# A change to a kernel

A Trainium2 kernel in raw Bass. Each change is traced through the code before it is run; then its result is given, and at the end why.

## The inputs

From the reference program:

~~~python
kernel_name = 'mk_adj_resnorm_d4_adj_64_10cda7'
~~~

The reference program's inputs, by name, type and shape:

~~~text
x: float32 [4096, 64]
adj: float32 [4096, 4096]
L0_gnn_weight: float32 [4, 64, 64]
L1_gnn_W_gat: float32 [64, 64]
L1_gnn_a_gat: float32 [128, 1]
L1_gnn_w_ih_e: float32 [192, 128]
L1_gnn_w_hh_e: float32 [192, 64]
L1_gnn_b_ih_e: float32 [192]
L1_gnn_b_hh_e: float32 [192]
L1_gnn_w_ih_n: float32 [192, 64]
L1_gnn_w_hh_n: float32 [192, 64]
L1_gnn_b_ih_n: float32 [192]
L1_gnn_b_hh_n: float32 [192]
L2_gnn_weight: float32 [64, 64]
L2_gnn_bias: float32 [64]
L3_gnn_weight: float32 [64, 64]
L3_gnn_bias: float32 [64]
~~~

## The kernel

This version passes the check below. Parts that the changes do not touch are left out, as marked.

~~~python
from contextlib import ExitStack
import numpy as np
import concourse.bass as bass
from concourse import mybir
ALU = mybir.AluOpType
ACT = mybir.ActivationFunctionType
AX_X = mybir.AxisListType.X
F32 = mybir.dt.float32
BF16 = mybir.dt.bfloat16
I16 = mybir.dt.int16
U8 = mybir.dt.uint8
P = 128
N = 4096
F = 64
NB = N // P
QC = 1024
NQ = N // QC
GB = 4
NS = NB // GB
HALF = 512
CB = QC // P
# ... lines 22 to 33 left out
DIST_SCALE = 2.0 ** -2
# ... lines 35 to 37 left out
FAR = 2.0 ** 40
def adjacency_stack(nc, adjT, x, xT, cheb_w, gatWT, gat_a2, wieT, wheT, bie, bhe, winT, whnT, bin_, bhn,
                    w2, b2, w3, b3, out):
    adj_slots = adjT.rearrange("(g k p) (q c) -> p g k q c", k=GB, p=P, c=QC)
    codes_dram = nc.dram_tensor("codes", [SLOTS, 2, P, GB * HALF], U8, kind="Internal").ap()
    ctx = ExitStack()
    with ctx:
# ... lines 45 to 48 left out
        ps = ctx.enter_context(nc.psum_tensor("ps", [P, 8, HALF], F32))
        WORK = 26 * 1024
        ring = sb("ring", [P, RING, GB, QC])
        X = sb("X", [P, NB, F])
# ... lines 53 to 55 left out
        turn_in = sb("turn_in", [P, QC])
# ... lines 57 to 59 left out
        stats = sb("stats", [P, 10, NB])
# ... lines 61 to 99 left out
        sets = [carve(2 * GB * QC // 2) for _ in range(2)]
# ... lines 101 to 105 left out
        row_sum = carve(NQ * QC).rearrange("p (q c) -> p q c", c=QC)
        count_in = carve(QC)
        spare = work[:, WORK - 2 * GB * QC:WORK].rearrange("p (r k c) -> p r k c", r=2, k=GB)
        assert at[0] <= WORK - 2 * GB * QC
        more_words = carve(2 * 2 * QC // 2, 0)
        less_words = carve(2 * 2 * QC // 2)
        negs_words = carve(2 * 2 * QC)
# ... lines 113 to 117 left out
        weighted_in = carve(QC)
        hT = carve(QC)[0:F + 1, :]
# ... lines 120 to 126 left out
        decay_rooms = [work[:, WORK - 2 * QC:WORK], ring[:, 1, 0:2, :].rearrange("p k c -> p (k c)"), more_words, less_words]
# ... lines 128 to 131 left out
        MOVE = 96
        U_COLS = 128
        KD = F + 5
        ROWS = 96
        fold_hi = carve(4 * HALF, 0).rearrange("p (i c) -> p i c", c=HALF)
        aggT = carve(N // 2)
        angles = carve(3 * QC).rearrange("p (u c) -> p u c", u=3)
        fold_odd = carve(8 * HALF).rearrange("p (i c) -> p i c", c=HALF)
        assert at[0] == 11 * QC
# ... lines 141 to 143 left out
        UT = dist_region[0:ROWS, :]
        signs_w = dist_region[MOVE:MOVE + 3, 0:N // 2].bitcast(BF16)
        signs_m = dist_region[MOVE:MOVE + 3, N // 2:N].bitcast(BF16)
        VT = carve(N)[0:ROWS, :]
        logs = [stage_words[:], carve(QC), turn_in[:]]
# ... lines 149 to 153 left out
        sums2_in = [turn_in[:]] * 3 + [x_moved_words[:, 0:QC]]
# ... lines 155 to 161 left out
        def own_blocks(slot, s):
            first = slot[:, 0, s * GB * P:(s * GB + 1) * P]
            return bass.AP(first.tensor, first.offset, [first.ap[0], (QC + P, GB), (1, P)])
        UNITS = NQ * (NQ + 1) // 2 * CB
        TURN_OF = (0, 1, 4, 5, 2, 3, 6, 7)
        class Unit:
            def __init__(self, n, J, I, k):
                self.n, self.J, self.I, self.k = n, J, I, k if J == I else TURN_OF[k]
                k = self.k
                self.off = J != I
                self.rows = J * CB + k
                self.log = logs[n % 3]
                self.angle = angles[:, n % 3, :]
                self.banks = 2 * (n % 2)
        off_left = [(J, I, k) for I in range(NQ) for J in range(I) for k in range(CB)]
        own_left = [(I, I, k) for I in range(NQ) for k in range(CB)]
        units, off_units, own_units = [], [], []
        for five in range(UNITS // 5):
            for kind in "OODOD" if five < UNITS // 5 - 1 else "OOODD":
                left, stream = (off_left, off_units) if kind == "O" else (own_left, own_units)
                u = Unit(len(units), *left.pop(0))
                u.place = len(stream)
                stream.append(u)
                units.append(u)
        for stream in (off_units, own_units):
            for u, before, after in zip(stream, [None] + stream, stream[1:] + [None]):
                u.first = not before or before.I != u.I
                u.last = not after or after.I != u.I
        ends = [u for u in units if u.last]
        for stream in (off_units, own_units):
            done = 0
            for u in stream:
                u.kept_before = done
                if u.last:
                    done = ends.index(u) + 1
        for u in units:
            u.sums = 4 if u.off else 5
            u.edges = ring[:, 0, u.place % 4, :] if u.off else ring[:, 1, u.place % 2, :]
        for u in off_units:
            u.offs = u.place
            u.quad = u.place // GB
            u.cols = slice(u.place % GB * P, (u.place % GB + 1) * P)
# ... lines 204 to 212 stand in the diff
        products_end = []
        n = 0
        for quad, end in enumerate(quad_ends):
            n = max(n, end + 3, LAST_AT + 4)
            left = list(range(CB))
            while left:
                turns = sum(units[i].off for i in (n - 1, n - 2) if i < UNITS)
                room = len(left) if end == quad_ends[-1] else 3 if quad < 2 else 2 if turns == 2 else 1
                products[n] += [(quad, c) for c in left[:room]]
                left = left[room:]
                n += 1
            products_end.append(n - 1)
        def unit_at(n):
            return units[n] if 0 <= n < UNITS else None
        def off_at(n):
            u = unit_at(n)
            return u if u and u.off else None
        PAIRS = 2 * NS
        L2_TILES = [(Q, s) for part in ((0, 1, 2, 3), (4, 5), (6, 7)) for Q in (0, 1) for s in part]
        L2_TILES += [(Q, s) for Q in (2, 3) for s in range(NS)]
        def ends_at(Q):
            return L2_TILES.index((Q, NS - 1))
        SUM_AT, READ_AT, SPREAD_AT = (15, 17, 25), (17, 19, 27), (18, 20, 28)
        TURN_AT, OUT_AT = (22, 23, 30), (24, 25)
        FOLD_BANKS = (0, 2, 4, 7)
        GROUPS = ((0, 1), (2,), (3,))
        ROOT_AT, SCALE_AT = (21, 29), (22, 30)
        ACT_ONLY = 12
        def wait_for_room(eng, i):
# ... lines 242 to 323 left out
        bias_added = sem("bias_added")
        ext_steps = sem("ext_steps")
        ext_ready = sem("ext_ready")
        uv_ready = sem("uv_ready")
        ut_copied = sem("ut_copied")
        vt_copied = sem("vt_copied")
        vt_tail_copied = sem("vt_tail_copied")
        signs_copied = sem("signs_copied")
# ... lines 332 to 342 left out
        weighted = sem("weighted")
# ... lines 344 to 374 left out
        class Tile:
            def __init__(self, t):
# ... lines 377 to 386 left out
                self.banks = 4 * (self.turn % 2)
# ... lines 388 to 394 left out
        for a in tiles:
# ... lines 396 to 405 left out
            else:
                a.slot = held.index(want)
# ... lines 408 to 419 left out
        def _(sp):
# ... lines 421 to 452 left out
            for i, (Q, s) in enumerate(L2_TILES):
# ... lines 454 to 456 left out
                src = codes_dram[Q * NS + s:Q * NS + s + 1].rearrange("a h p n -> p (a h) n")
                sp.dma_start(code_in[:, r].rearrange("p h k c -> p h (k c)"), src).then_inc(code_loaded[r], 16)
            def load_off(u):
                r = u.place // 2 % 2
                b = u.J * CB + u.k
                src = adj_slots[:, b // GB:b // GB + 1, b % GB:b % GB + 2, u.I:u.I + 1, :].rearrange(
                    "p a k b c -> p (a k) (b c)")
                sp.dma_start(ring[:, 0, 2 * r:2 * r + 2], src).then_inc(edges_in[0][r], 16)
            def load_own(u):
                src = adj_slots[:, u.rows // GB:u.rows // GB + 1, u.rows % GB, u.I:u.I + 1, :].rearrange(
                    "p a b c -> p (a b c)")
                sp.dma_start(u.edges, src).then_inc(edges_in[1][u.place % 2], 16)
            def load_strip(quad):
                J, I = units[quad_ends[quad]].J, units[quad_ends[quad]].I
                for t in range(2):
                    first = t * HALF + quad % 2 * 2 * P
                    src = adj_slots[:, I * 2:(I + 1) * 2, :, J:J + 1, first:first + 2 * P].rearrange(
# ... lines 474 to 481 left out
            for u in own_units[0:2]:
# ... lines 483 to 485 left out
            turns = [(own_units[i - 2].n + 1, 0, i) for i in range(2, len(own_units))]
            turns += [(off_units[i - 3].n + 1, 1, i) for i in range(4, len(off_units), 2)]
            turns += [(quad_ends[q - 2] + 1, 2, q) for q in range(2, len(quad_ends))]
            for done, kind, i in sorted(turns):
                if kind == 0:
                    sp.wait_ge(gathered, done)
                    load_own(own_units[i])
# ... lines 493 to 499 left out
        def _(pool):
# ... lines 501 to 506 left out
                step(nc.gpsimd.affine_select(out=ap, in_=ap, compare_op=ALU.not_equal, fill=fill, base=base,
                                             pattern=[[-1, width]], channel_multiplier=1))
            step(nc.gpsimd.memset(ident[:], 0.0))
            diagonal(ident[:], 0, 1.0, P)
            step(nc.gpsimd.memset(offdiag[:], 1.0))
            diagonal(offdiag[:], 0, 0.0, P)
            step(nc.gpsimd.memset(offdiag_b[:], 1.0))
            diagonal(offdiag_b[:], 0, 0.0, P)
            step(nc.gpsimd.memset(fold[:], 0.0))
            diagonal(fold[:], 0, 1.0, F)
            diagonal(fold[:], -F, 1.0, F)
            step(nc.gpsimd.memset(minus_ones[:], -1.0))
            step(nc.gpsimd.memset(ones[:], 1.0))
            step(nc.gpsimd.memset(ones_f[:], 1.0))
            step(nc.gpsimd.memset(pick[:], 0.0))
            for i in range(4):
                step(nc.gpsimd.memset(pick[i * 32:i * 32 + 1, 0:1], 0.5))
                step(nc.gpsimd.memset(pick[i * 32:i * 32 + 1, 1:2], -0.5))
            step(nc.gpsimd.memset(w3_pick[:], -1.0 / F))
            for h in range(2):
                diagonal(w3_pick[:, h * F:(h + 1) * F], -1, 1.0 - 1.0 / F, F)
                step(nc.gpsimd.memset(w3_pick[:, (h + 1) * F - 1:(h + 1) * F], 0.0))
            step(nc.gpsimd.memset(code_bias[:], MAX_NEIGH - CODE_BIAS))
            step(nc.gpsimd.memset(later_or_self[:], -1.0))
            step(nc.gpsimd.affine_select(out=later_or_self[:], in_=later_or_self[:], compare_op=ALU.is_gt, fill=0.0,
                                         base=0, pattern=[[-1, P]], channel_multiplier=1))
            diagonal(later_or_self[:], 0, CODE_BIAS, P)
            pool.sem_inc(consts_made, 1)
            for i in range(SLOTS):
                pool.wait_ge(code_loaded[i % RING], (i // RING + 1) * 16)
# ... lines 537 to 542 stand in the diff
                nc.gpsimd.tensor_scalar(signs_w[:, cols], UT[F:F + 3, cols], -FAR / DIST_SCALE, None,
                                        ALU.mult).then_inc(last_signs_copied, 1)
                pool.wait_ge(vt_tail_copied, 4 + h)
                pool.wait_ge(last_signs_copied, 2 * h + 1)
                nc.gpsimd.tensor_copy(signs_m[:, cols], VT[F:F + 3, cols]).then_inc(last_signs_copied, 1)
                pool.wait_ge(last_signs_copied, 2 * h + 2)
            for u in units:
                pool.wait_ge(g_made, u.n + 1)
                if u.off:
                    pool.wait_ge(edges_in[0][u.place // 2 % 2], (u.place // 4 + 1) * 16)
# ... lines 553 to 558 stand in the diff
        @block.tensor
        def _(pe):
            def first(n):
                if n == 0:
                    pe.wait_ge(weights_made, 1)
                if n >= 2:
                    pe.wait_ge(first_read, n - 1)
                pe.wait_ge(xT_in[n // 2], 16)
                for c in range(8):
                    b = n * 8 + c
                    part = xT_parts[n // 2][:, b % (NB // 2) * P:(b % (NB // 2) + 1) * P]
                    mm = nc.tensor.matmul(ps[:, 4 + n % 2, c * F:(c + 1) * F], part, w_first[:], start=True, stop=True)
                mm.then_inc(first_ready, 1)
            def att_weights():
                pe.wait_ge(first_read, 4)
                nc.tensor.matmul(ps[:, 4, 0:2], gatWT_sb[:], gat_a_sb[:], start=True, stop=True)
                nc.tensor.matmul(ps[:, 4, F:2 * F], w3_pick[:], w3_sb[:], start=True, stop=True)
                nc.tensor.matmul(ps[:, 5, 0:3 * F], gatWT_sb[:], winT_sb[:], start=True, stop=True).then_inc(
                    gat_ready, 1)
            def rank(a):
                u = a.ranked % 2
                for j in range(GB):
                    k = GB - 1 - j
                    bank = (2, 3, 6, 7)[k]
                    pe.wait_ge(later_made, a.ranked * GB + j + 1)
                    if j % 2 == 0 and a.ranked:
                        pe.wait_ge(codes_made, 2 * a.ranked - 1 + j // 2)
                    nc.tensor.matmul(ps[:, bank, :], later_or_self[:], mask[:, u, k, :], start=True, stop=False)
                    mm = nc.tensor.matmul(ps[:, bank, :], minus_ones[:], later[:, u, j, :], start=False, stop=True)
                    if j % 2:
# ... lines 589 to 603 left out
            def turn(n):
                last = tiles[n * NS]
                pe.wait_ge(product_copied, 2 * (n + 1))
                for c in range(CB):
                    mm = nc.tensor.matmul(ps[:, last.banks + c // 4, (c % 4) * P:(c % 4 + 1) * P],
                                          turn_in[:, c * P:(c + 1) * P], turn_w[:, last.p, :], start=True, stop=True)
                mm.then_inc(turned, 1)
                if last.p == 1:
# ... lines 612 to 622 left out
            for a in tiles:
# ... lines 624 to 633 left out
                for pair in range(2):
                    for h in range(2):
                        start, stop = a.s == 0 and pair == 0, a.s == NS - 1 and pair == 1
                        cols = slice(h * HALF, (h + 1) * HALF)
                        for i in range(2):
                            k = 2 * pair + i
                            mm = nc.tensor.matmul(ps[i * F:(i + 1) * F, a.banks + h, :], rows_of(a, k),
                                                  a.room[:, k, cols], start=start, stop=stop)
# ... lines 642 to 694 left out
            def hidden(n, blocks):
                pe.wait_ge(sums_weighted, n + 1)
                pe.wait_ge(scores_read, n + 1)
                for c in blocks:
                    bank, cols = 5 + c % 3, slice(c * P, (c + 1) * P)
                    if c >= 3:
                        pe.wait_ge(hid_read, n * CB + c - 2)
                    nc.tensor.matmul(ps[:, bank, :], hT[:, cols], w_hid[:].rearrange("p g n -> p (g n)"),
                                     start=True, stop=True)
                    nc.tensor.matmul(ps[:, bank, 0:3 * F], turn_in[:, cols], w_edge[:], start=False, stop=True,
                                     skip_group_check=True)
                    nc.tensor.matmul(ps[:, bank, 4 * F:7 * F], weighted_in[:, cols], w_att[:], start=False, stop=True,
# ... lines 707 to 721 left out
            for q in range(NQ):
                for m in range(PAIRS):
# ... lines 724 to 742 left out
                    for i in range(2):
# ... lines 744 to 747 left out
                        for h in range(2):
                            cols = slice(h * HALF, (h + 1) * HALF)
                            if start and q:
                                pe.wait_ge(sums_copied[h], 2 * q - 1)
                            nc.tensor.matmul(ps[0:F, h, :], rows, ring[:, r, k, cols], start=start, stop=stop)
                            nc.tensor.matmul(ps[F:P, h, :], rows, negs[:, pair, i, cols], start=start, stop=stop)
                            if start and q:
                                pe.wait_ge(sums_copied[h], 2 * q)
                            for t in range(3):
                                part = parts[:, g * GB + k, t * F:(t + 1) * F]
                                nc.tensor.matmul(ps[0:F, 2 + h, :], part, more[:, pair, i, cols],
                                                 start=start and t == 0, stop=stop and t == 2)
                                mm = nc.tensor.matmul(ps[F:P, 2 + h, :], part, less[:, pair, i, cols],
                                                      start=start and t == 0, stop=stop and t == 2)
                    mm.then_inc(pair_used, 1)
            def decayed(i):
                Q, s = L2_TILES[i]
# ... lines 765 to 769 left out
                if s == 0 and Q < 2:
                    for copied in sums_copied:
                        pe.wait_ge(copied, 2 * NQ)
                if s == 0 and Q == 2:
                    pe.wait_ge(hid_read, NB)
                    pe.wait_ge(support_read, NQ)
                for k in range(GB):
                    for h in range(2):
                        w = decay[i % DECAYS][:, k, h * HALF:(h + 1) * HALF].bitcast(BF16)
                        nc.tensor.matmul(ps[:, 2 * Q + h, :], parts2[:, s * GB + k, 0:2 * F], w,
                                         start=s == 0 and k == 0, stop=False)
                for k in (0, 2):
                    for h in range(2):
                        for t in range(2):
                            w = decay[i % DECAYS][:, k + t, h * HALF:(h + 1) * HALF].bitcast(BF16)
                            mm = nc.tensor.matmul(ps[t * F:(t + 1) * F, 2 * Q + h, :],
# ... lines 786 to 788 left out
            def fold_sums(Q):
                pe.wait_ge(sum2_copied, 2 * (Q + 1))
                for c in range(CB):
                    mm = nc.tensor.matmul(ps[:, FOLD_BANKS[Q], c * F:(c + 1) * F], sums2_in[Q][:, c * P:(c + 1) * P],
# ... lines 793 to 795 left out
            def turn_nodes(n):
# ... lines 797 to 800 left out
                mm.then_inc(uv_ready, 1)
            def wait_for_copies(n):
                pe.wait_ge(ut_copied, n)
                pe.wait_ge(vt_copied, n)
                pe.wait_ge(vt_tail_copied, n)
            def turn_last_nodes(h):
# ... lines 807 to 813 left out
                mm.then_inc(uv_ready, 1)
# ... lines 815 to 830 left out
            def distances(u):
                if u.first:
                    wait_for_copies(COPIED[u.I])
                if u.n >= 2:
                    pe.wait_ge(sum_made, u.n - 1)
                for h in range(2):
                    cols = slice(u.I * QC + h * HALF, u.I * QC + (h + 1) * HALF)
                    mm = nc.tensor.matmul(ps[:, u.banks + h, :], UT[:, u.rows * P:(u.rows + 1) * P], VT[:, cols],
                                          start=True, stop=True)
                mm.then_inc(dist_ready, 1)
            def push_apart(u):
                if u.first:
                    pe.wait_ge(signs_copied, 2 * min(u.I + 1, 3))
                if u.first and u.I == 3:
                    pe.wait_ge(last_signs_copied, 4)
                pe.wait_ge(prod_made, u.n + 1)
                for h in range(2):
                    cols = slice(u.I * QC + h * HALF, u.I * QC + (h + 1) * HALF)
                    mm = nc.tensor.matmul(ps[:, u.banks + h, :], signs_w[:, u.rows * P:(u.rows + 1) * P],
                                          signs_m[:, cols], start=False, stop=True, skip_group_check=True)
                mm.then_inc(far_added, 1)
            def move_x(n):
                bank = 5 if n else 7
                if n:
                    pe.wait_ge(direct_added, [u.n for u in ends].index(MOVED_AT[n] - 3) + 1)
                else:
                    pe.wait_ge(sum2_read, NQ)
                if n >= 2:
                    wait_for_copies(COPIED[n])
                for c in range(CB):
                    b = n * CB + c
                    mm = nc.tensor.matmul(ps[:, bank, c * F:(c + 1) * F], UT[0:F, b * P:(b + 1) * P], w3_sb[:],
                                          start=True, stop=True)
                mm.then_inc(moved_made, 1)
            def turn_g(u, h):
                if h == 0:
                    pe.wait_ge(g_made, u.n + 1)
                if u.offs or h:
                    pe.wait_ge(mirror_weighted, 2 * u.offs + h)
                else:
                    pe.wait_ge(sum2_copied, 2 * NQ)
                for c in range(GB):
                    mm = nc.tensor.transpose(ps[:, 6, c * P:(c + 1) * P],
                                             u.angle[:, (h * GB + c) * P:(h * GB + c + 1) * P], ident[:])
                mm.then_inc(g_turned, 1)
            def gather(u):
                pe.wait_ge(weighted, u.n + 1)
# ... lines 878 to 884 stand in the diff
                    pe.wait_ge(moved_kept, u.I + 1)
                for h in range(2):
                    mm = nc.tensor.matmul(ps[h * F:(h + 1) * F, u.sums, :], points[:, u.rows, :],
                                          u.edges[:, h * HALF:(h + 1) * HALF], start=u.first, stop=u.last)
                mm.then_inc(gathered, 1)
            def mirror_products(quad, c):
                u = units[quad_ends[quad]]
                if c == 0:
                    pe.wait_ge(points_made, 2 * (u.I + 1))
                    pe.wait_ge(mirror_weighted, 2 * GB * (quad + 1))
                    if quad:
                        pe.wait_ge(mirror_added, quad)
                    else:
                        wait_for_copies(COPIED[3])
                for t in range(2):
                    mm = nc.tensor.matmul(ps[t * F:(t + 1) * F, 7, 0:2 * P], points[:, u.I * CB + c, :],
                                          folded[quad % 2][c // 4][:, c % 4, t * 2 * P:(t + 1) * 2 * P],
                                          start=c == 0, stop=c == CB - 1)
                if c == CB - 1:
                    mm.then_inc(mirrored, 1)
            for i in range(12, SLOTS - 1):
                decayed(i)
                if i in SUM_AT:
                    fold_sums(SUM_AT.index(i))
                if i in TURN_AT:
                    turn_nodes(TURN_AT.index(i))
                if i == SLOTS - 3:
                    distances(units[0])
            for n in range(LAST_PERIOD):
                if unit_at(n):
# ... lines 915 to 925 left out
                if n in MOVED_AT:
                    move_x(MOVED_AT.index(n))
# ... lines 928 to 936 left out
            for n in range(NQ):
                for j in range(GB):
                    for h in range(2):
                        cols = slice(n * HALF + j * P, n * HALF + (j + 1) * P)
                        mm = nc.tensor.matmul(ps[:, 2 * n + h, j * P:(j + 1) * P], aggT[h * F:(h + 1) * F, cols],
                                              spread[h * F:(h + 1) * F, :], start=True, stop=True)
                mm.then_inc(agg_turned, 1)
        def copy_product(act, n):
            last = tiles[n * NS]
# ... lines 946 to 948 left out
            nc.scalar.activation(turn_in[:, HALF:QC], ps[:, last.banks + 1, :], ACT.Copy).then_inc(product_copied, 1)
# ... lines 950 to 966 left out
        def _(act):
# ... lines 968 to 1033 left out
            def copy_sums(n):
# ... lines 1035 to 1037 left out
                nc.scalar.activation(weighted_in[:, HALF:QC], ps[:, 1, :], ACT.Copy).then_inc(sums_copied[1], 1)
                nc.scalar.activation(turn_in[:, HALF:QC], ps[:, 3, :], ACT.Copy).then_inc(sums_copied[1], 1)
# ... lines 1040 to 1108 left out
                    if q >= 2 and m == 9:
                        copy_rows(q - 2)
                    if q and m == 10:
                        read_hidden(q - 1, range(4))
                    if q >= 2 and m == 11:
                        read_supports(q - 2)
                        part2(q - 2, 0)
                    if q and m == 11:
                        read_hidden(q - 1, range(4, CB))
                    if q >= 2 and m == 13:
                        part2(q - 2, 1)
                    if q and m == 15:
                        new_state(q - 1)
                    if q >= 2 and m == 15:
                        part2(q - 2, 2)
                    if q == NQ - 1 and m in (12, 14):
                        make_decays((m - 12) // 2)
            def copy_sums2(Q):
                act.wait_ge(decay_used, ends_at(Q) + 1)
                if Q:
                    act.wait_ge(sum2_turned, Q)
                else:
                    act.wait_ge(hid_ready, NB)
                nc.scalar.activation(sums2_in[Q][:, HALF:QC], ps[:, 2 * Q + 1, :], ACT.Copy).then_inc(sum2_copied, 1)
            def root2(g):
                quarters_in = GROUPS[g]
                blocks = slice(quarters_in[0] * CB, (quarters_in[-1] + 1) * CB)
                act.wait_ge(var_made[2], quarters_in[-1] + 1)
                nc.scalar.activation(stats[:, 4, blocks], stats[:, 3, blocks], ACT.Ln).then_inc(root2_made, 1)
                act.wait_ge(root2_made, 2 * g + 1)
# ... lines 1139 to 1150 stand in the diff
            copy_sums(3)
            copy_h(3)
            make_decays(2)
            make_decays(3)
            exps(3)
            make_decays(4)
            make_decays(5)
            root1(2)
            act.preload_act_table_set("exp_and_others")
            copy_rows(2)
            read_hidden(3, range(4))
            read_supports(2)
            part2(2, 0)
            read_hidden(3, range(4, CB))
            make_decays(6)
            part2(2, 1)
            new_state(3)
            make_decays(7)
            part2(2, 2)
            make_decays(8)
            make_decays(9)
            root1(3)
            act.preload_act_table_set("natural_log_exp_and_others")
            make_decays(10)
            copy_rows(3)
            read_supports(3)
            part2(3, 0)
            make_decays(11)
            part2(3, 1)
            make_decays(12)
            part2(3, 2)
            make_decays(13)
            for i in range(14, SLOTS):
                make_decays(i)
                if i in SUM_AT:
# ... lines 1186 to 1195 stand in the diff
                nc.scalar.activation(VT[F:ROWS, cols], ps[MOVE:U_COLS, 7, :], ACT.Copy).then_inc(vt_tail_copied, 1)
            def raise_dist(u):
                act.wait_ge(dist_ready, u.n + 1)
                if u.n >= 3:
                    act.wait_ge(g_made, u.n - 2)
                nc.scalar.activation(u.log, ps[:, u.banks:u.banks + 2, :].rearrange("p h c -> p (h c)"),
                                     ACT.Relu, bias=DIST_SCALE, scale=1.0).then_inc(raised, 1)
            raise_dist(units[0])
            for n in range(LAST_PERIOD):
                v = unit_at(n - 1)
                if v:
                    act.wait_ge(sum_made, v.n + 1)
                    nc.scalar.activation(v.angle, v.angle, ACT.Ln, bias=1.0, scale=2.0 / DIST_SCALE).then_inc(
                        angle_made, 1)
                u = unit_at(n)
                if u:
                    act.wait_ge(prod_made, u.n + 1)
                    nc.scalar.activation(u.log, u.log, ACT.Ln, bias=TINY_PROD, scale=1.0).then_inc(log_made, 1)
                    if u.n >= 3:
                        act.wait_ge(weighted, u.n - 2)
                        w = units[u.n - 3]
                        if w.off:
# ... lines 1218 to 1231 stand in the diff
                    copy_last_nodes((n - LAST_AT) // 2)
            def scale_sums(n):
                act.wait_ge(sums_read, n + 1)
                act.wait_ge(scales_made, 1)
                for c in range(CB):
                    b = n * CB + c
                    ins = nc.scalar.activation(Y[:, b, :], ps[:, 2 * n + c // GB, c % GB * P + F:(c % GB + 1) * P],
                                               ACT.Copy, scale=kc[:, b:b + 1])
                ins.then_inc(sums_scaled, 1)
            def square_move(n):
                act.wait_ge(move_made, n + 1)
                blocks = slice(n * CB, (n + 1) * CB)
                nc.scalar.activation(rooms[1][:, blocks, :], rooms[0][:, blocks, :], ACT.Square).then_inc(
                    move_squared, 1)
            def size_roots(i):
                two = slice(2 * i * CB, 2 * (i + 1) * CB)
                act.wait_ge(size_raised, i + 1)
                nc.scalar.activation(stats[:, 3, two], stats[:, 1, two], ACT.Ln).then_inc(size_act, 1)
                act.wait_ge(size_act, 3 * i + 1)
                nc.scalar.activation(stats[:, 2, two], stats[:, 3, two], ACT.Exp, scale=-0.5).then_inc(size_act, 1)
            def size_decay(i):
                two = slice(2 * i * CB, 2 * (i + 1) * CB)
                act.wait_ge(size_ready, i + 1)
                nc.scalar.activation(stats[:, 3, two], stats[:, 1, two], ACT.Exp, scale=-2.0).then_inc(size_act, 1)
            def square_rows(n):
                act.wait_ge(centred, n + 1)
                blocks = slice(n * CB, (n + 1) * CB)
                nc.scalar.activation(rooms[1][:, blocks, :], Y[:, blocks, :], ACT.Square).then_inc(far_squared, 1)
            def scale_rows(n):
# ... lines 1261 to 1292 left out
        def _(dve):
# ... lines 1294 to 1363 left out
            def copy_product_dve(n):
                last = tiles[n * NS]
# ... lines 1366 to 1368 left out
                V.tensor_copy(turn_in[:, 0:HALF], ps[:, last.banks, :]).then_inc(product_copied, 1)
            def read_turned(n):
                last = tiles[n * NS]
                dve.wait_ge(turned, n + 1)
                turned_rows = ps[:, last.banks:last.banks + 2, :].rearrange("p a (c f) -> p (a c) f", f=2 * F)
                if last.p == 0:
                    V.tensor_copy(T1[:, last.blocks, :], turned_rows[:, :, 0:F])
                if last.p == 1:
                    V.scalar_tensor_tensor(T2[:, last.blocks, :], turned_rows[:, :, 0:F], 2.0, X[:, last.blocks, :],
# ... lines 1378 to 1382 left out
                V.tensor_tensor(Y[:, last.blocks, :], turned_rows[:, :, F:2 * F], Y[:, last.blocks, :],
                                ALU.add).then_inc(turn_read, 1)
                if last.p == 1:
                    dve.wait_ge(counts_turned, n - NQ + 1)
                    V.tensor_copy(degrees[:, last.blocks, :],
                                  ps[:, 2, 0:2 * CB].rearrange("p (c n) -> p c n", n=2)).then_inc(counts_read, 1)
                if last.p == 2:
                    dve.wait_ge(turn_read, n + 1)
                    norm_sums(last.q + 1, T1[:, last.blocks, :])
# ... lines 1392 to 1562 left out
            def centre_rows(l, n):
                step = row_step(l, n, 0)
                blocks = slice(n * CB, (n + 1) * CB)
                dve.wait_ge(layer1_sum if l == 1 else bias_added, n + 1)
                step(V.tensor_reduce(stats[:, 0, blocks], Y[:, blocks, :], AX_X, ALU.add))
                step(V.tensor_scalar(stats[:, 1, blocks], stats[:, 0, blocks], 1.0 / F, None, ALU.mult))
                step(V.tensor_tensor(Y[:, blocks, :], Y[:, blocks, :],
                                     stats[:, 1, blocks].unsqueeze(2).broadcast_to(wide), ALU.subtract))
# ... lines 1571 to 1591 left out
            for q in range(NQ):
                for m in range(PAIRS):
# ... lines 1594 to 1622 left out
                    if q >= 2 and m == 4:
                        centre_rows(1, q - 2)
# ... lines 1625 to 1649 left out
            def copy_sums2(Q):
                dve.wait_ge(decay_used, ends_at(Q) + 1)
                if Q:
                    dve.wait_ge(sum2_turned, Q)
                else:
                    dve.wait_ge(hid_ready, NB)
                V.tensor_copy(sums2_in[Q][:, 0:HALF], ps[:, 2 * Q, :]).then_inc(sum2_copied, 1)
# ... lines 1657 to 1669 left out
                dve.wait_ge(ext_steps, 1)
                step(V.scalar_tensor_tensor(tmp, inv, -0.5, var, ALU.mult, ALU.mult))
                step(V.tensor_tensor(tmp, tmp, inv, ALU.mult))
                step(V.scalar_tensor_tensor(inv, tmp, 1.5, inv, ALU.add, ALU.mult))
                step(V.tensor_tensor(room2, total, inv, ALU.mult))
                step(V.tensor_tensor(norm2, room2, inv, ALU.mult))
                step(V.tensor_scalar(gap, norm2, -1.0, 1.0, ALU.mult, ALU.add))
                step(V.scalar_tensor_tensor(room2, gap, -1.0, gap, ALU.mult, ALU.max))
                step(V.tensor_scalar(room2, room2, TINY_GAP, None, ALU.max))
                step(V.reciprocal(U[:, blocks, U_A], room2))
            def scale2_words(g):
                step, blocks = scale2_step(g * SCALE2_STEPS + 9), blocks_of(g)
                inv, norm2, gap, row_scale = (stats[:, i, blocks] for i in (5, 6, 7, 9))
                u_a, u_b = U[:, blocks, U_A], U[:, blocks, U_B]
                step(V.tensor_tensor(row_scale, inv, u_a, ALU.mult))
                step(V.tensor_tensor(u_b, norm2, u_a, ALU.mult))
                step(V.tensor_tensor(U[:, blocks, U_E], u_b, u_a, ALU.add))
                step(V.tensor_scalar(U[:, blocks, U_POS], gap, 0.0, None, ALU.is_ge))
                step(V.tensor_scalar(U[:, blocks, U_NEG], gap, 0.0, None, ALU.is_lt))
                step(V.tensor_scalar(U[:, blocks, MOVE + 1], U[:, blocks, U_NEG], 0.5, None, ALU.mult))
                step(V.tensor_scalar(U[:, blocks, MOVE + 2], U[:, blocks, U_POS], 0.5, None, ALU.mult))
                step(V.tensor_scalar(U[:, blocks, MOVE + 3], u_a, -0.5, None, ALU.mult))
                step(V.tensor_scalar(U[:, blocks, MOVE + 4], u_b, -0.5, None, ALU.mult))
            def scale2_rows(g):
                for n in GROUPS[g]:
                    rows = slice(n * CB, (n + 1) * CB)
                    V.tensor_tensor(U[:, rows, 0:F], Y[:, rows, :],
                                    stats[:, 9, rows].unsqueeze(2).broadcast_to(wide), ALU.mult).then_inc(ext_ready, 1)
            def scale2(g):
                scale2_roots(g)
# ... lines 1700 to 1710 stand in the diff
                blocks = slice(Q * CB, (Q + 1) * CB)
                V.tensor_tensor(Y[:, blocks, :], ps[:, FOLD_BANKS[Q], :].rearrange("p (c f) -> p c f", f=F), Y[:, blocks, :],
                                ALU.add).then_inc(sum2_read, 1)
                dve.wait_ge(sum2_read, Q + 1)
                V.tensor_tensor(Y[:, blocks, :], Y[:, blocks, :], b2_sb[:].unsqueeze(1).broadcast_to(wide),
                                ALU.add).then_inc(bias_added, 1)
                centre_rows(2, Q)
            copy_sums(3)
            join_gate(2)
            end_gate(2)
            score_gate(3)
            share_gate(3)
            centre_rows(1, 2)
            row_spread(1, 2)
            weigh_sums(3)
            scale_rows1(2)
            rest2(2, 0)
            reset_gate(3)
            raw_gate(3)
            rest2(2, 1)
            update_gate(3)
            join_gate(3)
            end_gate(3)
            centre_rows(1, 3)
            row_spread(1, 3)
            scale_rows1(3)
            V.memset(U[:, :, F:U_COLS], 0.0).then_inc(ext_steps, 1)
            rest2(3, 0)
            make_decays(12)
            rest2(3, 1)
            make_decays(13)
            for i in range(14, SLOTS):
                make_decays(i)
                if i in SUM_AT:
                    copy_sums2(SUM_AT.index(i))
                if i in READ_AT:
                    read_sums2(READ_AT.index(i))
                if i in SPREAD_AT:
                    row_spread(2, SPREAD_AT.index(i))
                if i in SCALE_AT:
                    scale2(SCALE_AT.index(i))
                if i in OUT_AT:
                    copy_nodes(OUT_AT.index(i))
            gap = stats[:, 7, :]
            gap = stats[:, 7, :]
            def multiply(u):
                dve.wait_ge(raised, u.n + 1)
                V.scalar_tensor_tensor(u.log, ps[:, u.banks:u.banks + 2, :].rearrange("p h c -> p (h c)"), 0.0, u.log,
                                       ALU.max, ALU.mult).then_inc(prod_made, 1)
            def mirror_weights(u, h):
                dve.wait_ge(g_turned, 2 * u.offs + h + 1)
                if u.place % GB == 0 and h == 0:
                    dve.wait_ge(strip_in[u.quad % 2], (u.quad // 2 + 1) * 32)
                    if u.quad >= 2:
                        dve.wait_ge(mirrored, u.quad - 1)
                V.tensor_tensor(folded[u.quad % 2][h][:, :, u.cols], ps[:, 6, :].rearrange("p (b c) -> p b c", c=P),
                                strip(u.quad)[:, h * GB:(h + 1) * GB, u.cols], ALU.mult).then_inc(mirror_weighted, 1)
            sums_added = [0, 0]
            summed = set()
            def wait_for_sums():
                for added, times in zip((direct_added, mirror_added), sums_added):
                    if times:
                        dve.wait_ge(added, times)
            def add_sums(part, width, bank):
                sums = aggT[:, part * 2 * P:part * 2 * P + width]
                parts_in = {part, part + width // (2 * P) - 1}
                if parts_in & summed:
                    assert parts_in <= summed
                    return V.tensor_tensor(sums, sums, bank, ALU.add)
                summed.update(parts_in)
                return V.tensor_copy(sums, bank)
            def add_direct(u):
                dve.wait_ge(gathered, u.n + 1)
                wait_for_sums()
                add_sums(2 * u.I, HALF, ps[:, u.sums, :]).then_inc(direct_added, 1)
# ... lines 1786 to 1801 left out
                V.tensor_copy(kc[:, blocks], U[:, blocks, U_A]).then_inc(scale_steps, 1)
            def make_scales():
                step = steps_on(scale_steps, NQ)
                dve.wait_ge(scale_steps, NQ)
                step(V.tensor_scalar(kx, edge_sum[:], 1e-8, None, ALU.max))
                step(V.reciprocal(stats[:, 0, :], kx))
                step(V.tensor_scalar(kx, gap, MIN_NORM, -0.5, ALU.max, ALU.mult))
                step(V.tensor_tensor(kx, kx, stats[:, 0, :], ALU.mult))
                step(V.tensor_tensor(kc, kc, kx, ALU.mult))
                step(V.tensor_tensor(kc, kc, gap, ALU.mult))
                V.tensor_scalar(kc, kc, -DIST_SCALE, None, ALU.mult).then_inc(scales_made, 1)
            multiply(units[0])
            make_points(0)
            for n in range(LAST_PERIOD):
                v = unit_at(n - 3)
                if v and v.last:
                    add_direct(v)
                if n - 1 in products_end[:-1]:
                    quad = products_end.index(n - 1)
                    add_mirror(quad, units[quad_ends[quad]])
                v = unit_at(n - 1)
                if v:
                    dve.wait_ge(angle_made, v.n + 1)
                    dve.wait_ge(inv_made, v.n + 1)
                    V.scalar_tensor_tensor(v.angle, v.angle, ANGLE_CLIP, v.log, ALU.min, ALU.mult).then_inc(g_made, 1)
                if off_at(n - 2):
                    mirror_weights(units[n - 2], 0)
                u = unit_at(n)
                if u:
                    dve.wait_ge(root_made, u.n + 1)
# ... lines 1832 to 1848 stand in the diff
                if n == 6:
                    scale2_words(2)
                if n == 7:
                    scale2_rows(2)
                if n - 1 in MOVED_AT:
                    keep_moved(MOVED_AT.index(n - 1))
                if n in (LAST_AT + 1, LAST_AT + 3):
                    copy_last_nodes((n - LAST_AT) // 2)
                if n in POINTS_AT:
                    make_points(POINTS_AT.index(n) + 1)
                if n == SCALES_AT:
                    make_scales()
                if ROWS_AT <= n < ROWS_AT + NQ:
                    norm_rows(2, n - ROWS_AT)
            add_mirror(len(quad_ends) - 1, units[quad_ends[-1]])
            dve.wait_ge(direct_added, len(ends))
            dve.wait_ge(mirror_added, len(quad_ends))
            dve.wait_ge(normed[2], NQ)
            dve.wait_ge(scales_made, 1)
            step = steps_on(tail_steps)
            move, room = rooms
            def move_rows(n):
                blocks = slice(n * CB, (n + 1) * CB)
                sums = ps[:, 2 * n:2 * n + 2, :].rearrange("p h (c f) -> p (h c) f", f=2 * F)[:, :, 0:F]
                dve.wait_ge(agg_turned, n + 1)
                step(V.tensor_tensor(room[:, blocks, 0:F - 1], X[:, blocks, 1:F], sums[:, :, 0:F - 1], ALU.mult))
                step(V.tensor_scalar(room[:, blocks, F - 1:F], sums[:, :, F - 1:F], -0.5, None, ALU.mult))
                dve.sem_inc(sums_read, 1)
                step(V.tensor_reduce(stats[:, 0, blocks], room[:, blocks, :], AX_X, ALU.add))
                step(V.tensor_tensor(stats[:, 0, blocks], stats[:, 0, blocks], kx[:, blocks], ALU.mult))
# ... lines 1879 to 1982 left out
~~~

## The check

Each version is built for the chip and then run in the instruction-level simulator with its race detector on. The run must end, and the outputs must be finite and agree with the reference within bounds. A version can fail by a data race, a semaphore race, a deadlock, NaN or inf, wrong values, a read of memory that it has not written, or a refusal by the build. The simulator fills memory that was never written with NaN and refuses most reads of bytes that still belong to an earlier tile.

## Change 1, to the kernel above

~~~diff
--- before.py
+++ after.py
@@ -204,9 +204,9 @@
         quad_ends = [u.n for u in off_units if u.place % GB == GB - 1]
         LAST_PERIOD = UNITS + 3
         COPIED = (1, 2, 3, 5)
-        MOVED_AT = [3] + [u.n + 3 for u in own_units if u.last and u.I < NQ - 1]
+        MOVED_AT = [6] + [u.n + 3 for u in own_units if u.last and u.I < NQ - 1]
         LAST_AT = 8
-        POINTS_AT = [4, 14, 32]
+        POINTS_AT = [1, 14, 32]
         SCALES_AT = 48
         ROWS_AT = 50
         products = [[] for _ in range(LAST_PERIOD)]
@@ -537,6 +537,15 @@
                 wait_for_room(pool, i)
                 nc.gpsimd.tensor_scalar(decay[i % DECAYS][:, 3, :].rearrange("p (h c) -> p h c", h=2),
                                         code_in[:, i % RING, :, 3, :], 128.0, None, ALU.mult).then_inc(decay_pool, 1)
+            def copy_third_signs():
+                cols = slice(2 * QC, 3 * QC)
+                pool.wait_ge(ut_copied, 3)
+                nc.gpsimd.tensor_scalar(signs_w[:, cols], UT[F:F + 3, cols], -FAR / DIST_SCALE, None,
+                                        ALU.mult).then_inc(signs_copied, 1)
+                pool.wait_ge(vt_tail_copied, 3)
+                pool.wait_ge(signs_copied, 5)
+                nc.gpsimd.tensor_copy(signs_m[:, cols], VT[F:F + 3, cols]).then_inc(signs_copied, 1)
+                pool.wait_ge(signs_copied, 6)
             def copy_last_signs(h):
                 cols = slice(3 * QC + h * HALF, 3 * QC + (h + 1) * HALF)
                 pool.wait_ge(ut_copied, 4 + h)
@@ -553,6 +562,9 @@
                 else:
                     pool.wait_ge(edges_in[1][u.place % 2], (u.place // 2 + 1) * 16)
                 nc.gpsimd.tensor_tensor(u.edges, u.edges, u.angle, ALU.mult).then_inc(weighted, 1)
+                if u.n == 2:
+                    pool.wait_ge(weighted, u.n + 1)
+                    copy_third_signs()
                 if u.n in (LAST_AT + 3, LAST_AT + 5):
                     pool.wait_ge(weighted, u.n + 1)
                     copy_last_signs((u.n - LAST_AT - 3) // 2)
@@ -878,7 +890,6 @@
                 pe.wait_ge(points_made, 2 * (u.J + 1))
                 if u.n == 0:
                     wait_for_copies(3)
-                    pe.wait_ge(signs_copied, 6)
                 if u.first and u.kept_before:
                     pe.wait_ge(direct_added, u.kept_before)
                 if u.first and not u.off and u.I:
@@ -1139,12 +1150,18 @@
                 nc.scalar.activation(stats[:, 5, blocks], stats[:, 4, blocks], ACT.Exp, scale=-0.5).then_inc(
                     root2_made, 1)
             def copy_nodes(n):
-                act.wait_ge(vt_copied, n + 1)
+                act.wait_ge(uv_ready, n + 1)
                 cols = slice(n * QC, (n + 1) * QC)
                 banks = ps[:, 2 * n:2 * n + 2, :].rearrange("p h c -> p (h c)")
                 nc.scalar.activation(UT[:, cols], banks[0:ROWS], ACT.Copy, scale=-2.0 * DIST_SCALE).then_inc(
                     ut_copied, 1)
+            def copy_tails(n):
+                cols = slice(n * QC, (n + 1) * QC)
+                banks = ps[:, 2 * n:2 * n + 2, :].rearrange("p h c -> p (h c)")
                 nc.scalar.activation(VT[F:ROWS, cols], banks[MOVE:U_COLS], ACT.Copy).then_inc(vt_tail_copied, 1)
+            def copy_signs(n):
+                cols = slice(n * QC, (n + 1) * QC)
+                banks = ps[:, 2 * n:2 * n + 2, :].rearrange("p h c -> p (h c)")
                 nc.scalar.activation(signs_w[:, cols], banks[F:F + 3], ACT.Copy, scale=2.0 * FAR).then_inc(
                     signs_copied, 1)
                 nc.scalar.activation(signs_m[:, cols], banks[MOVE:MOVE + 3], ACT.Copy).then_inc(signs_copied, 1)
@@ -1186,10 +1203,13 @@
                     copy_sums2(SUM_AT.index(i))
                 if i in ROOT_AT:
                     root2(ROOT_AT.index(i))
+                if i in OUT_AT:
+                    copy_nodes(OUT_AT.index(i))
                 if i - 1 in OUT_AT:
-                    copy_nodes(OUT_AT.index(i - 1))
+                    copy_tails(OUT_AT.index(i - 1))
+                    copy_signs(OUT_AT.index(i - 1))
             def copy_last_nodes(h):
-                act.wait_ge(vt_copied, 4 + h)
+                act.wait_ge(uv_ready, 4 + h)
                 cols = slice(3 * QC + h * HALF, 3 * QC + (h + 1) * HALF)
                 nc.scalar.activation(UT[:, cols], ps[0:ROWS, 7, :], ACT.Copy, scale=-2.0 * DIST_SCALE).then_inc(
                     ut_copied, 1)
@@ -1218,14 +1238,15 @@
                             act.wait_ge(g_turned, 2 * w.offs + 2)
                     act.wait_ge(log_made, u.n + 1)
                     nc.scalar.activation(u.angle, u.log, ACT.Exp, scale=0.5).then_inc(root_made, 1)
+                if n == 0:
+                    copy_nodes(2)
                 if unit_at(n + 1):
                     raise_dist(units[n + 1])
                 if u:
                     nc.scalar.activation(u.log, u.log, ACT.Exp, scale=-0.5).then_inc(inv_made, 1)
                 if n == 0:
                     copy_sums2(NQ - 1)
-                if n == 1:
-                    copy_nodes(2)
+                    copy_tails(2)
                 if n == 4:
                     root2(2)
                 if n in (LAST_AT + 1, LAST_AT + 3):
@@ -1700,11 +1721,11 @@
                 scale2_words(g)
                 scale2_rows(g)
             def copy_nodes(n):
-                dve.wait_ge(uv_ready, n + 1)
+                dve.wait_ge(ut_copied, n + 1)
                 V.tensor_copy(VT[0:F, n * QC:(n + 1) * QC],
                               ps[0:F, 2 * n:2 * n + 2, :].rearrange("p h c -> p (h c)")).then_inc(vt_copied, 1)
             def copy_last_nodes(h):
-                dve.wait_ge(uv_ready, 4 + h)
+                dve.wait_ge(ut_copied, 4 + h)
                 V.tensor_copy(VT[0:F, 3 * QC + h * HALF:3 * QC + (h + 1) * HALF], ps[0:F, 7, :]).then_inc(vt_copied, 1)
             def read_sums2(Q):
                 dve.wait_ge(sum2_turned, Q + 1)
@@ -1832,17 +1853,19 @@
                     dve.wait_ge(far_added, u.n + 1)
                     V.scalar_tensor_tensor(u.angle, ps[:, u.banks:u.banks + 2, :].rearrange("p h c -> p (h c)"), 0.0,
                                            u.angle, ALU.max, ALU.add).then_inc(sum_made, 1)
+                if n == 0:
+                    copy_nodes(2)
                 if unit_at(n + 1):
                     multiply(units[n + 1])
                 if off_at(n - 2):
                     mirror_weights(units[n - 2], 1)
                 if n == 0:
                     copy_sums2(NQ - 1)
-                if n == 1:
-                    copy_nodes(2)
                 if n == 2:
                     read_sums2(NQ - 1)
                 if n == 3:
+                    centre_rows(2, NQ - 1)
+                if n == 4:
                     row_spread(2, NQ - 1)
                 if n == 5:
                     scale2_roots(2)
~~~

### Trace

1. The hunks in order.
- Constants: MOVED_AT[0] goes from 3 to 6 and POINTS_AT[0] from 4 to 1.
- Pool: new `copy_third_signs`, which reads UT and VT rows F to F+2, writes signs_w and signs_m columns 2048 to 3071, and adds two to signs_copied. It is called after unit 2's weighting.
- PE `gather`: `pe.wait_ge(signs_copied, 6)` is gone.
- ACT: `copy_nodes` is split into UT, tails and signs, and its first wait becomes uv_ready. The UT copy runs at i in OUT_AT and the rest one slot later. `copy_last_nodes` waits on uv_ready.
- ACT loop: copy_nodes(2) and copy_tails(2) run at n == 0.
- DVE: `copy_nodes` and `copy_last_nodes` wait on ut_copied. copy_nodes(2) runs at n == 0. `centre_rows(2, NQ - 1)` is added at n == 3, and `row_spread(2, NQ - 1)` moves to n == 4.

2. Does the reversed handshake deadlock? For quarter 0, PE runs turn_nodes(0) at i=22 and uv_ready reaches 1. ACT at i=24 waits uv_ready >= 1 and raises ut_copied to 1. DVE at i=24 waits ut_copied >= 1. Quarter 1 does the same at 23 and 25. Quarter 2 is turned at i=30, inside `range(12, SLOTS - 1)` with SLOTS 32, before PE's period loop, so ACT's `act.wait_ge(uv_ready, 3)` at n == 0 does not need anything later from itself. DVE scale2(1) is at i=30, ahead of DVE's period loop. ACT copy_nodes(2) stands after root_made in ACT's own order, and DVE's copy stands after its root_made wait. No cycle appears.

3. Do ACT and DVE now meet in one PSUM bank? ACT reads partitions 0 to 95 for UT, and DVE waits for that increment before reading 0 to 63 (quadrants 0 and 1). ACT's later tail read is 96 to 127, and its sign reads are 64 to 66 and 96 to 98 (quadrants 2 and 3). The PSUM page of the Trainium skill says that different quadrants of one bank may be accessed together. The same split holds for bank 7 in `copy_last_nodes`. Closed by `dve.wait_ge(ut_copied, n + 1)`.

4. Is bank 4 or 5 overwritten early without signs_copied >= 6? Unit 0 is off-diagonal with sums bank 4. Its gather keeps `wait_for_copies(3)`, which demands ut, vt and vt_tail at 3. Those are now all the PSUM reads of quarter 2, since Pool takes the signs from SBUF. Bank 5 is first used by unit 2, later on PE. This is covered.

5. Are the third signs right and in time? UT holds -2 * DIST_SCALE times the bank; times -FAR / DIST_SCALE gives 2 * FAR times the bank, as before. signs_m takes the same tail rows. Semaphore values: ACT makes 4 by i=26; Pool makes 5 and waits for 5, then makes 6. Pool gets there only past g_made >= 3, which rests on ACT work queued after copy_signs(1), so the 5 cannot be met by another mix. The kind pattern OODOD puts off place 8, the first with I=2, at n=13, and push_apart asks for 6 there. The own stream's I=2 is later. Pool's operands are all in SBUF. In time.

6. Does distances(units[0]) overwrite banks 0 and 1 under copy_signs(0)? It waits vt_tail_copied >= 2. copy_tails(1) is at ACT i=26, behind copy_signs(0) at i=25 on ACT's strict FIFO. For unit 1, banks 2 and 3, the deciding order is in left-out PE lines; the signs still follow the tail on ACT as they did.

7. MOVED_AT[0] = 6: PE writes bank 7 at n=6 after `sum2_read` NQ, which comes at DVE n=2. keep_moved(0) is DVE n=7, and stands after `scale2_rows(2)` in the same period; before, it was at n=4. turn_last_nodes(0) writes bank 7 next. ext_ready alone would not cover keep_moved(0); the body of turn_last_nodes is left out, so whether bank 7 is guarded stays undecided.

8. POINTS_AT[0] = 1: make_points(1) reads U of blocks 8 to 15, written by scale2(0) at i=22. Its remaining body and the place of points are left out. DVE's n=0 copy_sums2(3) has already waited decay_used 32, so the slot traffic is over. Nothing printed goes wrong.

9. Now the added `centre_rows(2, NQ - 1)` at n == 3. Who centred quarter 3 before? `read_sums2(Q)` ends with the printed lines `ALU.add).then_inc(bias_added, 1)` and `centre_rows(2, Q)`. The hunk touching read_sums2 shows only its head as context. The hunk offsets are +21 there (1700 to 1721) and +21 at the next hunk (1832 to 1853), so no line between them was taken out. read_sums2(NQ - 1) still runs at n == 2. Quarter 3 of layer 2 is therefore centred twice, at n=2 and at n=3.

10. Is the repeat harmless? In values nearly: centred rows have a sum near 0, so subtracting it changes little. In ordering it is another matter. Each call takes `step = row_step(l, n, 0)`, a counted position fixed by (2, 3, 0), so both calls get the same base b. The helper bodies are left out, but the named form `scale2_step(g * SCALE2_STEPS + 9)` and `steps_on(scale_steps, NQ)` with `dve.wait_ge(scale_steps, NQ)` show that such steps count absolute values from a given start.
First call: the reduce raises the count to b+1, a wait for b+1, then the scale raises it to b+2, and so on.
Second call: the semaphore already stands past those values. The reduce writes stats[:, 0, 24:32]; the wait for b+1 is already true, so it does not hold. `V.tensor_scalar(stats[:, 1, blocks], stats[:, 0, blocks], ...)` reads the bytes with no order to the reduce's completion.
The scale then feeds the subtract just as unguarded.

11. Does DVE's own queue close that? The Vector page says that the DRAIN does not make a same-engine read after write safe and that a semaphore is needed. bias_added >= 4 was already met at n=2 and orders nothing within the second call. No other wait stands between the reduce and the scale. row_spread(2, 3) at n=4 also starts from a base the doubled increments have passed, so its waits are met by the wrong increments too.

12. Weighing. The handshake, the signs and the banks close. Bank 7 in step 7 is possible but unseen. The doubled centring is met first, at DVE n=3, on every schedule: a read of stats right after its write under a stale wait. The race detector should name it as a data race; a semaphore report from the surplus increments is the second possibility, and wrong values are less likely. The forecast is a failure by data race.

Verdict before the run: it fails with a data race (chance of passing: 7 in 100).

### Result

The version failed with a data race.

~~~text
RaceCondition: Single-core race (core 0)
READ(stats) without proper synchronization with prior op WRITE(stats) which is DVE instruction #1070, but this READ is only synchronized with DVE instructions through #1066.
Prior Instruction I-13247 : DVE TensorReduce wait:S[bias_added]>=4 out=[dt.float32@stats_set+24:[[320, 128], [1, 8]]] in=[dt.float32@Y_set+1536:[[2048, 128], [64, 8], [1, 64]]] op=AluOpType.add axis=AxisListType.X  update:S[row_steps2]++1
Current Instruction I-13249 : DVE TensorScalarPtr wait:S[row_steps2]>=16 out=[dt.float32@stats_set+56:[[320, 128], [1, 8]]] in=[dt.float32@stats_set+24:[[320, 128], [1, 8]], 0.015625] op0=AluOpType.mult reverse0=False op1=AluOpType.bypass reverse1=False apply_transpose=False is_tensor_scalar_addr=False is_scalar_tensor_tensor=False is_tensor_tensor_scan=False negate_second_output=False  update:S[row_steps2]++1
~~~

## Trying a fix

Steps 9 and 10 found it: TensorReduce I-13247 is the second centring's reduce, and I-13249's row_steps2>=16 was already met by the first. The repair must centre quarter 3 once; guarding the call in read_sums2 keeps the change's new place at n == 3.

~~~diff
--- before.py
+++ after.py
@@ -1736,5 +1736,6 @@
                 V.tensor_tensor(Y[:, blocks, :], Y[:, blocks, :], b2_sb[:].unsqueeze(1).broadcast_to(wide),
                                 ALU.add).then_inc(bias_added, 1)
-                centre_rows(2, Q)
+                if Q < NQ - 1:
+                    centre_rows(2, Q)
             copy_sums(3)
             join_gate(2)
~~~

Each quarter of layer 2 is now centred once, so row_steps2 reaches 16 only by the reduce that the scale needs, and row_spread at n == 4 starts from its proper count. ACT's raise for unit 5 stands before root2(2), so the later spread should close no cycle. The remaining risk is bank 7: keep_moved(0) now follows scale2_rows(2), and the waits of turn_last_nodes are not printed. A pass is more likely than not. Chance of passing: 77 in 100.

The patched version passed the check.

The pass confirms that the doubled centring was the fault, and the guard cures it: quarter 3 is centred once, at `n == 3`, where the change put it. No order is added and no part of the change is given up. The forecast's points on the count of `row_spread` and on bank 7 rest on left-out lines; the pass showed no fault there, but the patched version was not run on a chip.

## Why change 1 failed

The rule: a wait orders a read after a write only if its value cannot be reached without that write's increment or one ordered after that write. It follows from the count a wait tests. Before the change each layer-2 quarter was centred once, from `read_sums2`, so each step's wait rested on its own increment.

A chip is exposed too: a stale read here would return the first call's row sums and subtract the mean twice (not run).

The trace in hindsight. The forecast was right. Steps 9 and 10 decided it: the hunk offsets showed that the old call survives, and the shared base makes the second call's waits stale. The message bears out step 10, and step 11 on `bias_added`.

Step 10 rested on the left-out body of `row_step`, inferred from sibling helpers. Step 11's remark on `row_spread` rested on an unprinted body, and the message does not show it.

Step 7 left bank 7 open because the body of `turn_last_nodes` is left out. The patched version keeps `MOVED_AT[0]` at 6 and passed the check, but that settles nothing about a chip. Step 8 likewise leaned on the unprinted rest of `make_points`.

To carry over. When a change schedules a helper call at a new place, check that no old caller, nested ones included, still makes it with the same arguments. If the helper's waits are absolute counts fixed by its arguments, a second call with the same arguments finds them already met.
